# A change to a kernel

A Trainium2 kernel in raw Bass. Each change is traced through the code before it is run; then its result is given, and at the end why.

## The inputs

From the reference program:

~~~python
kernel_name = 'mk_adj_resnorm_d1_adj_r2_74aac1'
_drawn_inputs = setup_inputs
def setup_inputs(seed: int=0):
    np.random.seed(seed)
    _w = jnp.asarray
    def _rec_inputs():
        import jax
        import jax.numpy as jnp
        _gk = jax.random.key(seed)
        x = -9.806e-05 + 1 * jax.random.normal(jax.random.fold_in(_gk, 1), (8192, 128), jnp.float32)
        _w = (1.0 + jnp.arange(8192, dtype=jnp.float32)) ** (-0.5)
        _w = _w / _w.mean()
        _pij = jnp.clip(0.000244141 * _w[:, None] * _w[None, :], 0.0, 1.0)
        _a = jax.random.uniform(jax.random.fold_in(_gk, 2), (8192, 8192)) < _pij
        _a = jnp.logical_or(_a, jnp.eye(8192, dtype=bool))
        _af = _a.astype(jnp.float32)
        _af = _af * jax.random.uniform(jax.random.fold_in(_gk, 3), (8192, 8192), jnp.float32, 0.05, 1)
        adj = _af
        return (x, adj)
    x, adj = _rec_inputs()
    def _L0_gnn_setup():
        import jax, jax.numpy as jnp
        import numpy as np
        def _lap_mul(A, x):
            d = 1.0 / jnp.sqrt(jnp.sum(A, axis=-1))
            return d[:, None] * (A @ (d[:, None] * x))
        key = jax.random.key(seed)
        k1, k2, k3, k4, k5, k6 = jax.random.split(key, 6)
        N, D_IN, D_OUT = (2048, 128, 128)
        x = jax.random.normal(k1, (N, D_IN), dtype=jnp.float32)
        A = jax.random.uniform(k2, (N, N), dtype=jnp.float32)
        s1 = 1.0 / np.sqrt(D_IN)
        W1 = jax.random.uniform(k3, (D_IN, D_OUT), minval=-s1, maxval=s1, dtype=jnp.float32)
        b1 = jax.random.uniform(k4, (D_OUT,), minval=-s1, maxval=s1, dtype=jnp.float32)
        W2 = jax.random.uniform(k5, (D_IN, D_OUT), minval=-s1, maxval=s1, dtype=jnp.float32)
        b2 = jax.random.uniform(k6, (D_OUT,), minval=-s1, maxval=s1, dtype=jnp.float32)
        return {'x': x, 'A': A, 'W1': W1, 'b1': b1, 'W2': W2, 'b2': b2, 'sigma': 1, 'k': 4}
    _L0_gnn_all = _L0_gnn_setup()
    _L0_gnn_in = {k: v for k, v in _L0_gnn_all.items() if k in ('W1', 'b1', 'W2', 'b2')}
    del _L0_gnn_all
    return {'x': x, 'adj': adj, 'L0_gnn_W1': _L0_gnn_in['W1'], 'L0_gnn_b1': _L0_gnn_in['b1'], 'L0_gnn_W2': _L0_gnn_in['W2'], 'L0_gnn_b2': _L0_gnn_in['b2']}
def setup_inputs(seed=0):
    import zlib
    import numpy as np
    out = dict(_drawn_inputs(seed))
    spreads = {}
    factors = {}
    for name, (base, spread) in spreads.items():
        noise = np.random.default_rng([zlib.crc32(name.encode()), seed]).standard_normal(out[name].shape)
        drawn = base * np.exp(spread * noise) if base else spread * noise
        out[name] = jnp.asarray(drawn.astype(out[name].dtype))
    for name, factor in factors.items():
        out[name] = (out[name] * factor).astype(out[name].dtype)
    return out
~~~

## The kernel

This version passes the check below. Parts that the changes do not touch are left out, as marked.

~~~python
import concourse.bass as bass
from concourse import mybir
from contextlib import ExitStack
def resnorm_graph_kernel(nc, x_in, adj_in, w1_in, b1_in, w2_in, b2_in, out):
    fp32 = mybir.dt.float32
    bf16 = mybir.dt.bfloat16
    u32 = mybir.dt.uint32
    fp32r = mybir.dt.float32r
    ALU = mybir.AluOpType
    ACT = mybir.ActivationFunctionType
    X = mybir.AxisListType.X
    ds = bass.ds
    P = 128
    N = P * (x_in.shape[1] // P)
    BLOCKS = N // P
    SB = adj_in.shape[2] // 4
    SUPERS = N // SB
    PER = SB // P
    HALF = PER // 2
    HCOLS = HALF * SB
    BANK = 512
    K = 4
    EPS_DIST, EPS_NORM = 1e-10, 1e-5
    F = P
    SPLIT_FIRST = SUPERS // 2
    LAG = PER + 4
    BEHIND = (BLOCKS - LAG) // 2
    PIECES = 8
    PB = PIECES // HALF
    PCOLS = SB // PB
    PERIOD = 2 * SUPERS
    EARLY = BLOCKS // (2 * SUPERS)
    LATE = SUPERS - EARLY
    SLOTS = 4
    def tri(i):
        return i * (i + 1) // 2
    LOW = tri(SUPERS)
# ... lines 38 to 45 stand in the diff
            down_k = [(ii, k) for ii in range(k + 1, SUPERS)]
            along = [(k + 1, gg) for gg in range(k + 2, SUPERS)] + [(k + 1, k + 1)]
            if len(along) > 2:
# ... lines 49 to 90 left out
    y2_rows = nc.dram_tensor("y2_rows", (N, F), fp32).ap()
    ctx = ExitStack()
    with ctx:
        def sb(name, shape, dt=fp32):
            return ctx.enter_context(nc.sbuf_tensor(name, shape, dt))
        def sem(name):
            return ctx.enter_context(nc.semaphore(name))
        base = (nc.sbuf_base + 31) // 32 * 32
        WORD, ROWS = 4, N * 4
        sb("arena", [P, 6 * N + 3 * SB])
        def at(name, offset, shape, dt=fp32):
            return nc.alloc_sbuf_tensor_at(name, shape, dt, offset=base + offset)
        A, B, C, D, E = (i * ROWS for i in range(5))
# ... lines 104 to 117 left out
        d_rows = at("d_rows", C + 3 * SB * WORD, [BLOCKS, P])
        scores = [at("scores_even", A, [P, N]), at("scores_odd", B, [P, N])]
        z_h = at("z_h", C, [P, N], fp32r)
        z_l = at("z_l", D, [P, N], fp32r)
        quarters = at("quarters", E, [P, HALF, SB])
        lower_quarters = at("lower_quarters", E, [P, HALF, SB], fp32r)
        y2_now = at("y2_now", E + HCOLS * WORD, [P, 2, HALF * F])
        y2_l = at("y2_l", E + HCOLS * WORD, [P, 2, HALF * F], fp32r)
# ... lines 126 to 136 stand in the diff
        UP = len(upper_pieces)
        y_stage = at("y_stage", 6 * ROWS + SB * WORD, [P, 2, HALF * F])
        def tile_half(n, h, start=0, size=HCOLS):
            if parked(n):
                return park[:, h * HCOLS + start:h * HCOLS + start + size]
            at_slot = (RING_NO[n] * 2 + h) % SLOTS * HCOLS + start
            return ring[:, at_slot:at_slot + size]
        def raw_at(v):
            return (2 * len(ring_tiles) - 4 + v) % SLOTS * HCOLS
# ... lines 146 to 151 left out
        def y1_upper(gg, start=0, size=SB):
            return y1_h[gg][:, start:start + size]
        x_res = [y_stage[:, :, :].rearrange("p h n -> p (h n)"), x_y2[:, :]]
        rows_t = at("rows_t", 6 * ROWS, [BLOCKS, 3, P])
        rows_bf = at("rows_bf", 6 * ROWS + 3 * P * WORD, [BLOCKS, 3, P], bf16)
        ident = sb("ident", [P, P])
# ... lines 158 to 162 left out
        b2 = sb("b2", [P, F])
        row_sum = sb("row_sum", [P, BLOCKS])
        d1 = sb("d1", [P, BLOCKS])
        d2 = d1
# ... lines 167 to 170 left out
        near = top_at[:, :, 0:K]
        small = sb("small", [P, 4, PER])
        dist = sb("dist", [P, 2, PER, K])
        stat = sb("stat", [P, 4, PER])
        prod_ps = ctx.enter_context(nc.psum_tensor("prod_ps", [P, 2 * SB], fp32))
        score_ps = ctx.enter_context(nc.psum_tensor("score_ps", [P, 2 * SB], fp32))
        sums_ps = score_ps[:, 0:PER]
        z_ps = score_ps[:, SB:2 * SB]
        def low_ps(p, start=0, size=SB):
            if PRODUCT[p][0] == SUPERS - 1:
                return score_ps[:, SB + start:SB + start + size]
# ... lines 182 to 189 stand in the diff
        s_zeroed = sem("conv_zeroed")
        s_tile = [sem("tile_half0_landed"), sem("tile_half1_landed")]
        s_prod_half = sem("product_halves_done")
        s_y1h = sem("y1_upper_parts_ready")
        s_y1l = sem("y1_lower_parts_ready")
        s_added = sem("products_added")
# ... lines 196 to 221 left out
        s_zl = sem("z_lower_parts_ready")
        s_y2now = [sem("y2_now_half0_landed"), sem("y2_now_half1_landed")]
# ... lines 224 to 226 left out
        s_piece = sem("pieces_multiplied")
        s_y2h = sem("y2_upper_halves_ready")
        s_y2l = sem("y2_lower_halves_ready")
        s_y2late = sem("y2_late_landed")
        s_sqt = sem("sq_transposed")
        s_split = sem("sq_split_steps")
        s_sqst = sem("sq_rows_stored")
        s_sqld = sem("sq_rows_landed")
        s_chunk = sem("score_chunks_in_psum")
        s_evac = sem("score_chunks_copied")
        s_top = sem("tops_ready")
        s_at = sem("tops_located")
        s_dist = sem("distance_steps")
        s_exp = sem("similarity_steps")
        s_deg = sem("degree_steps")
        s_deg_root = sem("degree_roots_ready")
        s_y2 = sem("y2_supers_ready")
# ... lines 244 to 257 stand in the diff
        y2_view = y2_rows.rearrange("(s b p) f -> s p b f", b=PER, p=P)
        b2_row = b2_in.rearrange("(a f) -> a f", a=1)
        block = ctx.enter_context(nc.Block())
        @block.sync
        def _(sp):
            def load_half(tile, ii, gg, h, to, free):
                for s, v in free:
                    sp.wait_ge(s, v)
                if not (isinstance(tile, int) and tile == 0):
                    sp.wait_ge(s_tile[h], tile * 16)
                sp.dma_start(to, adj_in[ds((ii * SUPERS + gg) * 2 + h, 1), :, :].rearrange("a p n -> p (a n)")
                             ).then_inc(s_tile[h], 16)
# ... lines 270 to 302 left out
            def store_group(g):
                sp.wait_ge(s_y2, g + 1)
                sp.dma_start(y2_view[ds(g, 1), :, :, :].rearrange("a p b f -> p (a b) f"),
                             x_y2[:, :].rearrange("p (b f) -> p b f", f=F)).then_inc(s_y2st, 16)
# ... lines 307 to 313 left out
            def load_quarters(w, gg, h):
                for b in range(HALF):
# ... lines 316 to 320 left out
                    source = adj_in[ds(half, 1), :, b * SB:(b + 1) * SB]
# ... lines 322 to 349 left out
            gg = EARLY - 1
            load_quarters(gg * PERIOD + 1, gg, 1)
            store_group(2 * gg)
            next_group(2 * gg + 1)
# ... lines 354 to 395 stand in the diff
        @block.gpsimd
        def _(pool):
            pool.dma_start(w1[:, :], w1_in).then_inc(s_const, 16)
            pool.dma_start(w2[:, :], w2_in).then_inc(s_const, 16)
            pool.dma_start(b1[:, :], b1_in.rearrange("(f a) -> f a", a=1)).then_inc(s_const, 16)
            pool.dma_start(b2[:, :], b2_row.to_broadcast([P, F])).then_inc(s_const, 16)
            nc.gpsimd.memset(ident[:, :], 0.0).then_inc(s_memset, 1)
# ... lines 403 to 417 left out
            def lower_pieces(w):
                for i in range(PIECES):
                    b, at_c = i // PB, ds(i % PB * PCOLS, PCOLS)
# ... lines 421 to 430 left out
            def lower_y2(gg, h):
                pool.wait_ge(s_y2h, gg * 2 + h + 1)
                nc.gpsimd.tensor_tensor(y2_l[:, h, :], y2_now[:, h, :], y2_h[:, h, :].bitcast(fp32),
                                        ALU.subtract).then_inc(s_y2l, 1)
# ... lines 435 to 445 left out
            scale_x(SUPERS - 1)
            pool.wait_ge(s_at, BLOCKS)
# ... lines 448 to 459 stand in the diff
                act.wait_ge(s_sums, ii + 1)
                if ii > 0:
                    act.wait_ge(s_d, ii)
                nc.scalar.activation(small[:, 1, :], sums_ps, ACT.Sqrt).then_inc(s_root, 1)
                nc.scalar.copy(row_sum[:, ii * PER:(ii + 1) * PER], sums_ps).then_inc(s_sums_c, 1)
            def keep_product(p):
                ii = PRODUCT[p][0]
                act.wait_ge(s_prod_half, low_done(p, 1))
                nc.scalar.copy(conv1_t[:, ii * SB:(ii + 1) * SB], low_ps(p)).then_inc(s_low, 1)
            def pre_activation(k):
# ... lines 470 to 472 left out
                nc.scalar.activation(pre_z[:, :], z_ps, ACT.Identity, bias=b1[:, 0:1]).then_inc(s_prez, 1)
# ... lines 474 to 509 left out
            last = SUPERS - 1
# ... lines 511 to 530 left out
            def distance_root(g):
                act.wait_ge(s_dist, g * 2 + 2)
                nc.scalar.activation(dist[:, 0], dist[:, 0], ACT.Sqrt).then_inc(s_exp, 1)
            def similarity(g):
                act.wait_ge(s_exp, g * 2 + 1)
                nc.scalar.activation(dist[:, 1], dist[:, 0], ACT.Exp, scale=-0.5).then_inc(s_exp, 1)
            def degree_root(g):
                act.wait_ge(s_deg, g * 3 + 2)
                nc.scalar.activation(small[:, 1, :], small[:, 0, :], ACT.Sqrt).then_inc(s_deg_root, 1)
            def search(t):
# ... lines 541 to 543 left out
                for q in range(PER // 2):
# ... lines 545 to 558 left out
                    if g >= 0 and t % PER == 1 and q == 2:
                        similarity(g)
                    if g >= 0 and t % PER == 2 and q == 2:
                        degree_root(g)
            for t in range(BLOCKS):
                if t == LAG:
                    upper_y2(0, 0)
                    upper_y2(0, 1)
# ... lines 567 to 578 stand in the diff
                ii = TILE[n][0]
                for h in range(2):
# ... lines 581 to 583 left out
                nc.vector.tensor_tensor(half_sum[:, :], tile_half(n, 0), tile_half(n, 1), ALU.add).then_inc(s_summed, 1)
                dve.wait_ge(s_summed, n + 1)
                nc.vector.tensor_tensor(half_sum[:, :2 * SB], half_sum[:, :2 * SB], half_sum[:, 2 * SB:],
                                        ALU.add).then_inc(s_fold, 1)
                dve.wait_ge(s_fold, n + 1)
                if n == FIRST_OF[ii]:
                    if ii == SUPERS - 1:
                        dve.wait_ge(s_sums, 1)
                    nc.vector.tensor_tensor(acc[ii][:, :], half_sum[:, :SB], half_sum[:, SB:2 * SB],
                                            ALU.add).then_inc(s_acc, 1)
# ... lines 594 to 613 left out
            last = SUPERS - 1
# ... lines 615 to 690 left out
            dve.wait_ge(s_split, 1)
            nc.vector.tensor_copy(rows_bf[:, 0, :], rows_t[:, 1, :]).then_inc(s_split, 1)
            dve.wait_ge(s_split, 2)
            nc.vector.tensor_tensor(rows_t[:, 2, :], rows_t[:, 1, :], rows_bf[:, 0, :],
                                    ALU.subtract).then_inc(s_split, 1)
            dve.wait_ge(s_split, 3)
            nc.vector.tensor_copy(rows_bf[:, 1, :], rows_t[:, 2, :]).then_inc(s_split, 1)
            dve.wait_ge(s_split, 4)
            nc.vector.tensor_tensor(rows_bf[:, 2, :], rows_t[:, 2, :], rows_bf[:, 1, :],
                                    ALU.subtract).then_inc(s_split, 1)
            for count in range(4, SUPERS):
                lower_z(count, split_order[count])
            def top_values(t):
                dve.wait_ge(s_evac, t * PER + PER)
                nc.vector.max(top[:, t, :], scores[t % 2][:, :]).then_inc(s_top, 1)
# ... lines 706 to 716 stand in the diff
                target = conv2_t[:, ds((u % SUPERS) * SB, SB)]
                nc.vector.tensor_tensor(target, target, prod_ps[:, ds((m % 2) * SB, SB)], ALU.add
                                        ).then_inc(s_added, 1)
            def squared_distances(g):
                at = slice(g * PER, (g + 1) * PER)
                nc.vector.scalar_tensor_tensor(dist[:, 0], best[:, at, :], -2.0,
                                               sq[:, at].unsqueeze(2).to_broadcast([P, PER, K]),
                                               ALU.mult, ALU.add).then_inc(s_dist, 1)
            def positive_distances(g):
                dve.wait_ge(s_dist, g * 2 + 1)
                nc.vector.tensor_scalar(dist[:, 0], dist[:, 0], 0.0, EPS_DIST, ALU.max, ALU.add).then_inc(s_dist, 1)
            def keep_similarities(g):
                dve.wait_ge(s_exp, g * 2 + 2)
                nc.vector.tensor_reduce(small[:, 3, :], dist[:, 1], X, ALU.add).then_inc(s_deg, 1)
                nc.vector.tensor_copy(sim[:, g * PER:(g + 1) * PER, :], dist[:, 1])
            def degrees(g):
                dve.wait_ge(s_deg, g * 3 + 1)
                nc.vector.tensor_tensor(small[:, 0, :], small[:, 3, :], row_sum[:, g * PER:(g + 1) * PER],
                                        ALU.add).then_inc(s_deg, 1)
            def inverse_roots(g):
                dve.wait_ge(s_deg_root, g + 1)
                nc.vector.reciprocal(d2[:, g * PER:(g + 1) * PER], small[:, 1, :]).then_inc(s_deg, 1)
            for t in range(BLOCKS):
                g, r = t // PER - 1, t % PER
                top_values(t)
                if g >= 0 and r == 0:
                    positive_distances(g)
                if g >= 0 and r == 1:
                    degrees(g)
                if t % 2 == 1 and t > LAG:
# ... lines 747 to 839 stand in the diff
                pe.wait_ge(s_tile[h], tile * 16 + 16)
                for b in range(HALF):
                    for c in range(SB // BANK):
# ... lines 843 to 850 stand in the diff
                if h == 0:
                    pe.wait_ge(s_y1, gg + 1)
                    if ii < SUPERS - 1 and KEPT_NO[ii, gg] > 1:
                        pe.wait_ge(s_low, KEPT_NO[ii, gg] - 1)
                    if 0 < gg and ii < SUPERS - 1:
                        pe.wait_ge(s_low, KEPT_NO[ii, gg - 1] + 1)
                        for c in range(SB // BANK):
                            nc.tensor.matmul(low_ps(p, c * BANK, BANK), ident[:, :],
# ... lines 859 to 863 left out
            def row_sums(ii):
# ... lines 865 to 867 left out
                for b in range(PER):
                    last = nc.tensor.matmul(sums_ps[:, b:b + 1], acc[ii][:, b * P:(b + 1) * P], ones[:, :],
# ... lines 870 to 885 left out
            def first_layer(k):
# ... lines 887 to 891 left out
                for c in range(SB // BANK):
                    last = nc.tensor.matmul(z_ps[:, c * BANK:(c + 1) * BANK], w1[:, :],
                                            lap_t[:, c * BANK:(c + 1) * BANK], start=True, stop=True)
                last.then_inc(s_zps, 1)
            def squares(k):
# ... lines 897 to 899 left out
                for b in range(PER):
                    last = nc.tensor.matmul(sums_ps[:, b:b + 1], z_sq[:, b * P:(b + 1) * P], ones[:, :],
                                            start=True, stop=True)
                last.then_inc(s_sqps, 1)
            def high_pass(k, j, h, q, i, still, moving):
                v = row_start(k) + j * 2 + h
                for b in range(q * 2, q * 2 + 2):
                    for c in range(SB // BANK):
                        at_ps = (k + 1) % 2 * SB + c * BANK
# ... lines 909 to 950 left out
            def inner_products(t, c):
                for i, (still, moving) in enumerate(((z_h, z_h), (z_h, z_l), (z_l, z_h))):
                    for n in range(c * (SB // BANK), (c + 1) * (SB // BANK)):
                        last = nc.tensor.matmul(score_ps[:, n % 4 * BANK:(n % 4 + 1) * BANK],
# ... lines 955 to 967 left out
            def piece(w, i):
                u, h, b, c = w // 2, w % 2, i // PB, i % PB
                if i == 0:
                    if h == 0:
                        pe.wait_ge(s_added, u + (PROD2 - 1))
                    pe.wait_ge(s_y2l, (w // PERIOD) * 2 + h + 1)
                pe.wait_ge(s_lpiece, w * PIECES + i + 1)
                at_ps = (u + PROD2) % 2 * SB + c * PCOLS
                for n, (still, moving) in enumerate((
                        (y2_h, upper_pieces[i % UP][:, :]), (y2_l, upper_pieces[i % UP][:, :]),
                        (y2_h, lower_quarters[:, b, c * PCOLS:(c + 1) * PCOLS]))):
                    for at_c in range(0, PCOLS, BANK):
                        last = nc.tensor.matmul(prod_ps[:, at_ps + at_c:at_ps + at_c + BANK],
                                                still[:, h, b * F:(b + 1) * F], moving[:, at_c:at_c + BANK],
# ... lines 982 to 1036 stand in the diff
    import concourse.bacc as bacc
    from concourse import mybir as _mybir
    from concourse.bass_utils import run_bass_kernel_spmd as run
# ... lines 1040 to 1057 left out
~~~

## The check

Each version is built for the chip and then run in the instruction-level simulator with its race detector on. The run must end, and the outputs must be finite and agree with the reference within bounds. A version can fail by a data race, a semaphore race, a deadlock, NaN or inf, wrong values, a read of memory that it has not written, or a refusal by the build. The simulator fills memory that was never written with NaN and refuses most reads of bytes that still belong to an earlier tile. The race detector takes semaphore waits and drains, with what follows from them, as order. Queue order serves between TensorE's matmuls and transposes, except in the row-tile case below; on another engine it does not order a compute instruction's write after an earlier compute instruction's read, whatever the distance. It also counts as data races, when nothing orders them, two engines on one PSUM bank and 32-partition quadrant, reads included; two matmuls from different row tiles of one tiling mode into one bank and quadrant; and two Pool instructions in which different Q7 cores both read or both write the same 16 partitions, the cores being counted from each operand's start partition. A wait on an engine's compute instruction covers its earlier compute instructions. Most reads of SBUF or PSUM bytes last written under another tensor's name are refused, padding included.

## Change 1, to the kernel above

~~~diff
--- before.py
+++ after.py
@@ -38,8 +38,22 @@
     HIGH = LOW - SUPERS
     TILES1 = SUPERS * SUPERS
     PROD2 = LOW + HIGH
-    TILE_OF = TILES1 - LOW
-    TILE_LATE = TILE_OF - BEHIND
+    LAGGED = EARLY * SUPERS - BEHIND
+    RAW_SLOTS, UPPER_SLOTS = 6, 4
+    UNITS_OF = PER // 2
+    SPLIT_TILES = (0, 1, 2, 3)
+    UNITS = [(i, EARLY * SUPERS - LAGGED + i - (EARLY - 1) * SUPERS, EARLY - 1, k, i > 0)
+             for i in range(LAGGED) for k in range(UNITS_OF)]
+    UNITS += [(LAGGED + g, g, EARLY + j, k, j in SPLIT_TILES)
+              for g in range(SUPERS) for j in range(LATE) for k in range(UNITS_OF)]
+    SPLIT_UNITS = [u for u, unit in enumerate(UNITS) if unit[4]]
+    SPLIT_NO = {u: n for n, u in enumerate(SPLIT_UNITS)}
+    GROUP_UNITS = LATE * UNITS_OF
+    LAG_UNITS = LAGGED * UNITS_OF
+    def group_unit(u):
+        return (u - LAG_UNITS) // GROUP_UNITS, (u - LAG_UNITS) % GROUP_UNITS
+    Y2_SPLIT_AT = {min(6 + 2 * j, LAG_UNITS - 8 + j) if j < LATE - 1 else LAG_UNITS - 6: j for j in SPLIT_TILES}
+    Y2_SPLIT_NO = {j: n for n, (u, j) in enumerate(sorted(Y2_SPLIT_AT.items()))}
     def first_reading():
         tiles = [(0, gg) for gg in range(1, SUPERS)] + [(0, 0)]
         for k in range(SUPERS - 1):
@@ -126,11 +140,19 @@
         x_y2 = at("x_y2", E + (HCOLS + SB) * WORD, [P, SB])
         neg_half_sq = at("neg_half_sq", E + (HCOLS + 2 * SB) * WORD, [P, N // 4], bf16)
         conv2_t = at("conv2_t", E + ROWS, [P, N])
-        y2_late = at("y2_late", A, [P, LATE * SB])
-        near_sum, total_t, row_out, row_sq = (
-            at(f"late{i}", A + (LATE + i) * SB * WORD, [P, SB]) for i in range(4))
-        gathered = [at(f"gathered{i}", B + i * PER * K * F * WORD, [P, PER * K * F]) for i in range(2)]
-        late_ring = at("late_ring", C, [P, 2 * 2 * HCOLS])
+        y2_late = at("y2_late", D + LATE * SB * WORD, [P, LATE * SB])
+        y2_late_l = at("y2_late_l", D + LATE * SB * WORD, [P, LATE * SB], fp32r)
+        y2_late_h = at("y2_late_h", D, [P, LATE * SB], fp32r)
+        y2_lagged = at("y2_lagged", E + (HCOLS + 2 * SB) * WORD, [P, SB])
+        total_t = at("total_t", E + (HCOLS + 2 * SB) * WORD, [P, SB])
+        row_out = at("row_out", E + (HCOLS + 3 * SB) * WORD, [P, SB])
+        gathered = [at(f"gathered{i}", B + i * PER * K * F * WORD, [P, K, PER * F]) for i in range(2)]
+        raw_at_unit = [E, *(C + i * 2 * SB * WORD for i in range(4)), E + 2 * SB * WORD]
+        unit_raw = [at(f"unit_raw{i}", raw_at_unit[i], [P, 2 * SB]) for i in range(RAW_SLOTS)]
+        unit_lower = [at(f"unit_lower{i}", raw_at_unit[i], [P, 2 * SB], fp32r) for i in range(RAW_SLOTS)]
+        unit_upper = [at(f"unit_upper{i}", A + i * 2 * SB * WORD, [P, 2 * SB], fp32r) for i in range(UPPER_SLOTS)]
+        halves = at("halves", 6 * ROWS, [P, PER, 6])
+        mean_var = at("mean_var", 6 * ROWS + PER * 6 * WORD, [P, PER, 2])
         y2_h = at("y2_h", 6 * ROWS, [P, 2, HALF * F], fp32r)
         upper_pieces = [at(f"upper_piece{i}", (6 * ROWS + SB * WORD if i < 2 else E + (HCOLS + 3 * SB) * WORD)
                            + i % 2 * PCOLS * WORD, [P, PCOLS], fp32r) for i in range(4)]
@@ -182,8 +204,7 @@
             at_ps = KEPT_NO[PRODUCT[p]] % 2 * SB + start
             return prod_ps[:, at_ps:at_ps + size]
         rows_ps = score_ps[0:BLOCKS, BANK:BANK + P]
-        turned_ps = score_ps[:, 0:SB]
-        dense_ps = score_ps[:, SB:2 * SB]
+        dense_ps = [score_ps[:, i * SB:(i + 1) * SB] for i in range(2)]
         s_const = sem("const_landed")
         s_x = sem("x_landed")
         s_memset = sem("constants_set")
@@ -244,14 +265,26 @@
         s_y2st = sem("y2_stored")
         s_xg = sem("x_group_landed")
         s_gath = [sem("gathered_even"), sem("gathered_odd")]
+        s_unit = [sem(f"late_unit{i}_landed") for i in range(RAW_SLOTS)]
+        s_uup = sem("late_upper_units_ready")
+        s_uused = sem("late_upper_units_multiplied")
+        s_ulow = sem("late_lower_units_ready")
+        s_udone = sem("late_units_done")
+        s_y2lh = sem("y2_late_upper_parts_ready")
+        s_y2ll = sem("y2_late_lower_parts_ready")
         s_wgt = sem("gathered_weighted")
+        s_nhalf = sem("near_pairs_added")
         s_nsum = sem("near_sums_ready")
         s_turn = sem("near_sums_turned")
-        s_tot = sem("totals_ready")
         s_dense = sem("dense_in_psum")
-        s_norm = sem("norm_steps")
-        s_var = sem("variances_summed")
+        s_xb = sem("x_and_b2_added")
+        s_rows = sem("rows_before_norm")
+        s_half_stats = sem("half_row_stats")
+        s_stats = sem("row_stats")
+        s_eps = sem("variances_ready")
         s_nroot = sem("norm_roots_ready")
+        s_scale = sem("norm_scales_ready")
+        s_shift = sem("norm_shifts_ready")
         s_done = sem("rows_done")
         s_xres = [sem("x_res_even"), sem("x_res_odd")]
         s_out = sem("out_stored")
@@ -354,42 +387,48 @@
             with sp.Fori(gg * SUPERS + 1, BEHIND) as q:
                 for h in range(2):
                     load_quarters(q * 2 + h, gg, h)
-            sp.wait_ge(s_piece, 2 * BEHIND * PIECES)
-            sp.dma_start(y2_now[:, :, :].rearrange("p h (b f) -> p (h b) f", f=F),
-                         y2_view[EARLY - 1:EARLY, :, :, :].rearrange("a p b f -> p (a b) f")).then_inc(s_y2now[0], 16)
-            def late_half(m, ii, gg, h, slot_no):
-                load_half(m + TILE_LATE, ii, gg, h, late_ring[:, ds(slot_no * (2 * HCOLS) + h * HCOLS, HCOLS)],
-                          [(s_prod_half, m * 2 - 3 + h - 2 * BEHIND)])
-            sp.wait_ge(s_chunk, BLOCKS * PER)
-            with sp.Fori(BEHIND % SUPERS, SUPERS) as ii:
-                m = ii + (PROD2 + (EARLY - 1) * SUPERS)
-                for h in range(2):
-                    late_half(m, ii, EARLY - 1, h, m % 2)
-            store_group(SUPERS - 1)
-            sp.wait_ge(s_y2st, 16 * SUPERS)
-            sp.wait_ge(s_at, BLOCKS)
-            sp.dma_start(y2_late[:, :].rearrange("p (s b f) -> p s b f", f=F, b=PER),
-                         y2_view[EARLY:SUPERS].rearrange("s p b f -> p s b f")).then_inc(s_y2late, 16)
-            def late_tile(ii, j):
-                for h in range(2):
-                    late_half(ii * LATE + j + (PROD2 + EARLY * SUPERS), ii, EARLY + j, h, j % 2)
-            def load_x(g, p):
-                sp.dma_start(x_res[p], x_in[:, ds(g * SB, SB)]).then_inc(s_xres[p], 16)
+            def load_unit(u):
+                q, ii, gg, k, split = UNITS[u]
+                if u >= RAW_SLOTS:
+                    sp.wait_ge(s_udone, u - RAW_SLOTS + 1)
+                source = adj_in[(ii * SUPERS + gg) * 2 + k // 2:(ii * SUPERS + gg) * 2 + k // 2 + 1, :,
+                                k % 2 * 2 * SB:(k % 2 + 1) * 2 * SB]
+                sp.dma_start(unit_raw[u % RAW_SLOTS][:, :], source.rearrange("a p n -> p (a n)")
+                             ).then_inc(s_unit[u % RAW_SLOTS], 16)
+            def load_late(first, last):
+                sp.dma_start(y2_late[:, (first - EARLY) * SB:(last - EARLY) * SB].rearrange("p (s b f) -> p s b f", f=F, b=PER),
+                             y2_view[first:last].rearrange("s p b f -> p s b f")).then_inc(s_y2late, 16)
+            def load_x(g):
+                if g >= 2:
+                    sp.wait_ge(s_rows, g - 1)
+                sp.dma_start(x_res[g % 2], x_in[:, g * SB:(g + 1) * SB]).then_inc(s_xres[g % 2], 16)
             def store(g):
                 sp.wait_ge(s_done, g + 1)
-                sp.dma_start(out[:, ds(g * SB, SB)], row_out[:, :]).then_inc(s_out, 16)
-            load_x(0, 0)
-            load_x(1, 1)
-            with sp.Fori(0, 2) as ii:
-                for j in range(LATE):
-                    late_tile(ii, j)
-            with sp.Fori(1, SUPERS // 2) as q:
-                for p in range(2):
-                    for j in range(LATE):
-                        late_tile(q * 2 + p, j)
-                        if j == 0:
-                            store(q * 2 + p - 2)
-                            load_x(q * 2 + p, p)
+                sp.dma_start(out[:, g * SB:(g + 1) * SB], row_out[:, :]).then_inc(s_out, 16)
+            sp.wait_ge(s_piece, (2 * BEHIND - 1) * PIECES + PIECES // 2)
+            load_unit(0)
+            sp.wait_ge(s_chunk, BLOCKS * PER - 1)
+            sp.dma_start(y2_lagged[:, :].rearrange("p (b f) -> p b f", f=F),
+                         y2_view[EARLY - 1:EARLY, :, :, :].rearrange("a p b f -> p (a b) f")).then_inc(s_y2now[0], 16)
+            sp.wait_ge(s_chunk, BLOCKS * PER)
+            for u in range(1, RAW_SLOTS - 1):
+                load_unit(u)
+            sp.wait_ge(s_piece, 2 * BEHIND * PIECES)
+            load_unit(RAW_SLOTS - 1)
+            load_late(EARLY, SUPERS - 1)
+            load_x(0)
+            for u in range(RAW_SLOTS, len(UNITS)):
+                if u == 11:
+                    store_group(SUPERS - 1)
+                if u == 13:
+                    sp.wait_ge(s_y2st, 16 * SUPERS)
+                    load_late(SUPERS - 1, SUPERS)
+                    load_x(1)
+                g, k = group_unit(u)
+                if g >= 2 and k == 2:
+                    store(g - 2)
+                    load_x(g)
+                load_unit(u)
             store(SUPERS - 2)
             store(SUPERS - 1)
             sp.wait_ge(s_out, 16 * SUPERS)
@@ -448,12 +487,13 @@
             pool.wait_ge(s_y2st, 16 * SUPERS)
             for g in range(SUPERS):
                 if g >= 2:
-                    pool.wait_ge(s_nsum, g - 1)
-                for j in range(PER * K):
-                    nc.gpsimd.indirect_dma_start(
-                        gathered[g % 2][:, j * F:(j + 1) * F], None, y2_rows,
-                        bass.IndirectOffsetOnAxis(ap=near[:, g * PER + j // K, j % K:j % K + 1], axis=0)
-                    ).then_inc(s_gath[g % 2], 16)
+                    pool.wait_ge(s_turn, g - 1)
+                for k in range(K):
+                    for b in range(PER):
+                        nc.gpsimd.indirect_dma_start(
+                            gathered[g % 2][:, k, b * F:(b + 1) * F], None, y2_rows,
+                            bass.IndirectOffsetOnAxis(ap=near[:, g * PER + b, k:k + 1], axis=0)
+                        ).then_inc(s_gath[g % 2], 16)
         @block.scalar
         def _(act):
             def root(ii):
@@ -567,12 +607,56 @@
                     for i in range(PB):
                         upper_piece(0, i)
                 search(t)
-            distance_root(SUPERS - 1)
-            similarity(SUPERS - 1)
-            degree_root(SUPERS - 1)
-            with act.Fori(0, SUPERS) as g:
-                act.wait_ge(s_norm, g * 8 + 7)
+            def upper_unit(u):
+                n = SPLIT_NO[u]
+                act.wait_ge(s_unit[u % RAW_SLOTS], (u // RAW_SLOTS + 1) * 16)
+                if n < UPPER_SLOTS:
+                    act.wait_ge(s_at, BLOCKS - 1)
+                else:
+                    act.wait_ge(s_uused, n - UPPER_SLOTS + 1)
+                    act.wait_ge(s_ulow, n - UPPER_SLOTS + 1)
+                nc.scalar.copy(unit_upper[n % UPPER_SLOTS][:, :], unit_raw[u % RAW_SLOTS][:, :]).then_inc(s_uup, 1)
+            def upper_late(j):
+                act.wait_ge(s_y2late, 16 if j < LATE - 1 else 32)
+                nc.scalar.copy(y2_late_h[:, j * SB:(j + 1) * SB], y2_late[:, j * SB:(j + 1) * SB]).then_inc(s_y2lh, 1)
+            def weight(g, first, last):
+                if first == 0:
+                    act.wait_ge(s_gath[g % 2], (g // 2 + 1) * 16 * PER * K)
+                for n in range(first, min(last, PER * K)):
+                    b, k = n // K, n % K
+                    rows = gathered[g % 2][:, k, b * F:(b + 1) * F]
+                    w = nc.scalar.mul(rows, rows, sim[:, g * PER + b, k:k + 1])
+                    if n == PER * K - 1:
+                        w.then_inc(s_wgt, 1)
+            def norm_root(g):
+                act.wait_ge(s_eps, g + 1)
                 nc.scalar.activation(stat[:, 2, :], stat[:, 1, :], ACT.Sqrt).then_inc(s_nroot, 1)
+            def normalize(g):
+                act.wait_ge(s_shift, g + 1)
+                for b in range(PER):
+                    rows = row_out[:, b * F:(b + 1) * F]
+                    last = nc.scalar.activation(rows, rows, ACT.Identity, bias=stat[:, 0, b:b + 1], scale=stat[:, 3, b:b + 1])
+                last.then_inc(s_done, 1)
+            for u in range(len(UNITS)):
+                if u == UNITS_OF + UPPER_SLOTS:
+                    distance_root(SUPERS - 1)
+                    similarity(SUPERS - 1)
+                    degree_root(SUPERS - 1)
+                if u in SPLIT_NO:
+                    upper_unit(u)
+                if u in Y2_SPLIT_AT:
+                    upper_late(Y2_SPLIT_AT[u])
+                g, k = group_unit(u)
+                if g >= 0:
+                    at_n = (k if g > 0 else k - 3) * 3
+                    if 0 <= at_n < PER * K:
+                        weight(g, at_n, at_n + 3)
+                if g >= 1 and k == 9:
+                    norm_root(g - 1)
+                if g >= 1 and k == 11:
+                    normalize(g - 1)
+            norm_root(SUPERS - 1)
+            normalize(SUPERS - 1)
         @block.vector
         def _(dve):
             def sum_tile(n):
@@ -706,11 +790,11 @@
             def top_places(t):
                 dve.wait_ge(s_top, t + 1)
                 nc.vector.max_index(top_at[:, t, :], top[:, t, :], scores[t % 2][:, :]).then_inc(s_at, 1)
-            def follow(pair, late=False):
+            def follow(pair):
                 u = pair - LAG // 2
                 m = u + PROD2
-                if late:
-                    dve.wait_ge(s_prod_half, m * 2 + (2 - 2 * BEHIND))
+                if u >= BEHIND:
+                    dve.wait_ge(s_udone, (u - BEHIND + 1) * UNITS_OF)
                 else:
                     dve.wait_ge(s_piece, u * (2 * PIECES) + 2 * PIECES)
                 dve.wait_ge(s_added, m)
@@ -747,93 +831,112 @@
                     if t == LAG + 1:
                         dve.wait_ge(s_zeroed, 1)
                     follow(t // 2)
+                if t == BLOCKS - 1:
+                    dve.wait_ge(s_top, t + 1)
+                    squared_distances(t // PER)
+                    positive_distances(t // PER)
                 top_places(t)
                 if g >= 0 and r == 0:
                     keep_similarities(g)
                 if g >= 0 and r == 1:
                     inverse_roots(g)
-                if r == PER - 1:
+                if r == PER - 1 and t < BLOCKS - 1:
                     dve.wait_ge(s_top, t + 1)
                     squared_distances(t // PER)
-            positive_distances(SUPERS - 1)
+            dve.wait_ge(s_at, BLOCKS)
             keep_similarities(SUPERS - 1)
             degrees(SUPERS - 1)
-            inverse_roots(SUPERS - 1)
-            with dve.Fori(BLOCKS // 2, EARLY * SUPERS + LAG // 2) as pair:
-                follow(pair, True)
-            def late_sums(g, q, p):
-                rows = gathered[p][:, :].rearrange("p (b k f) -> p b k f", k=K, f=F)
-                dve.wait_ge(s_gath[p], (q + 1) * (16 * PER * K))
+            def lower_unit(u):
+                n = SPLIT_NO[u]
+                dve.wait_ge(s_uup, n + 1)
+                nc.vector.tensor_tensor(unit_lower[u % RAW_SLOTS][:, :], unit_raw[u % RAW_SLOTS][:, :],
+                                        unit_upper[n % UPPER_SLOTS][:, :].bitcast(fp32), ALU.subtract).then_inc(s_ulow, 1)
+            def lower_late(j):
+                dve.wait_ge(s_y2lh, Y2_SPLIT_NO[j] + 1)
+                at_j = slice(j * SB, (j + 1) * SB)
+                nc.vector.tensor_tensor(y2_late_l[:, at_j], y2_late[:, at_j], y2_late_h[:, at_j].bitcast(fp32),
+                                        ALU.subtract).then_inc(s_y2ll, 1)
+            def pair_near(g):
+                dve.wait_ge(s_wgt, g + 1)
+                rows = gathered[g % 2]
+                nc.vector.tensor_tensor(rows[:, 0:2, :], rows[:, 0:2, :], rows[:, 2:4, :], ALU.add).then_inc(s_nhalf, 1)
+            def sum_near(g):
+                dve.wait_ge(s_nhalf, g + 1)
+                rows = gathered[g % 2]
+                nc.vector.tensor_tensor(rows[:, 0, :], rows[:, 0, :], rows[:, 1, :], ALU.add).then_inc(s_nsum, 1)
+            def totals(g):
+                dve.wait_ge(s_turn, g + 1)
+                if g > 0:
+                    dve.wait_ge(s_dense, g)
+                at_ps = (EARLY * SUPERS + g) % 2 * SB
+                nc.vector.tensor_tensor(total_t[:, :], conv2_t[:, g * SB:(g + 1) * SB], prod_ps[:, at_ps:at_ps + SB],
+                                        ALU.add).then_inc(s_added, 1)
+            def add_b2(g):
+                dve.wait_ge(s_xres[g % 2], (g // 2 + 1) * 16)
+                x3 = x_res[g % 2].rearrange("p (b f) -> p b f", f=F)
+                nc.vector.tensor_tensor(x3, x3, b2[:, :].unsqueeze(1).to_broadcast([P, PER, F]), ALU.add).then_inc(s_xb, 1)
+            def rows_of(g):
+                dve.wait_ge(s_dense, g + 1)
+                dve.wait_ge(s_xb, g + 1)
+                if g > 0:
+                    dve.wait_ge(s_out, g * 16)
                 for b in range(PER):
-                    w = nc.vector.tensor_tensor(
-                        rows[:, b], rows[:, b],
-                        sim[:, ds(g * PER + b, 1), :].rearrange("p a k -> p (a k)").unsqueeze(2).to_broadcast([P, K, F]),
-                        ALU.mult)
-                w.then_inc(s_wgt, 1)
-                dve.wait_ge(s_wgt, g + 1)
-                if not (isinstance(g, int) and g == 0):
-                    dve.wait_ge(s_turn, g)
-                nc.vector.tensor_reduce(near_sum[:, :].rearrange("p (b f) -> p b f", f=F),
-                                        rows.rearrange("p b k f -> p b f k"), X, ALU.add).then_inc(s_nsum, 1)
-            def totals(g):
-                dve.wait_ge(s_prod_half, g * (2 * LATE) + 2 * (PROD2 + EARLY * SUPERS + LATE - BEHIND))
-                nc.vector.tensor_tensor(conv2_t[:, ds(g * SB, SB)], conv2_t[:, ds(g * SB, SB)],
-                                        prod_ps[:, ds((g % 2) * SB, SB)], ALU.add).then_inc(s_added, 1)
-                dve.wait_ge(s_added, g + (PROD2 + EARLY * SUPERS + 1))
-                dve.wait_ge(s_turn, g + 1)
-                if not (isinstance(g, int) and g == 0):
-                    dve.wait_ge(s_dense, g)
-                nc.vector.tensor_tensor(total_t[:, :], turned_ps, conv2_t[:, ds(g * SB, SB)],
-                                        ALU.add).then_inc(s_tot, 1)
-            def finish(g, q, p):
-                at = ds(g * PER, PER)
-                out3 = row_out[:, :].rearrange("p (b f) -> p b f", f=F)
-                sq3 = row_sq[:, :].rearrange("p (b f) -> p b f", f=F)
-                n = [0]
-                def step(ins):
-                    n[0] += 1
-                    ins.then_inc(s_norm, 1)
-                    dve.wait_ge(s_norm, g * 8 + n[0])
-                x3 = x_res[p][:, :].rearrange("p (b f) -> p b f", f=F)
-                dve.wait_ge(s_xres[p], q * 16 + 16)
-                nc.vector.tensor_tensor(x3, x3, b2[:, :].unsqueeze(1).to_broadcast([P, PER, F]), ALU.add
-                                        ).then_inc(s_norm, 1)
-                n[0] = 1
-                dve.wait_ge(s_dense, g + 1)
-                if not (isinstance(g, int) and g == 0):
-                    dve.wait_ge(s_out, g * 16)
-                step(nc.vector.tensor_tensor(out3, dense_ps.rearrange("p (b f) -> p b f", f=F),
-                                             d2[:, at].unsqueeze(2).to_broadcast([P, PER, F]), ALU.mult))
-                step(nc.vector.tensor_tensor(row_out[:, :], row_out[:, :], x_res[p][:, :], ALU.add))
-                step(nc.vector.tensor_reduce(stat[:, 0, :], out3, X, ALU.add))
-                nc.vector.scalar_tensor_tensor(out3, stat[:, 0, :].unsqueeze(2).to_broadcast([P, PER, F]), -1.0 / F,
-                                               out3, ALU.mult, ALU.add).then_inc(s_norm, 1)
-                dve.wait_ge(s_norm, g * 8 + 5)
-                nc.vector.tensor_tensor(row_sq[:, :], row_out[:, :], row_out[:, :], ALU.mult).then_inc(s_norm, 1)
-                dve.wait_ge(s_norm, g * 8 + 6)
-                nc.vector.tensor_reduce(stat[:, 0, :], sq3, X, ALU.add).then_inc(s_var, 1)
-                dve.wait_ge(s_var, g + 1)
-                nc.vector.tensor_scalar(stat[:, 1, :], stat[:, 0, :], 1.0 / F, EPS_NORM, ALU.mult,
-                                        ALU.add).then_inc(s_norm, 1)
+                    at_b = slice(b * F, (b + 1) * F)
+                    last = nc.vector.scalar_tensor_tensor(row_out[:, at_b], dense_ps[g % 2][:, at_b],
+                                                          d2[:, g * PER + b:g * PER + b + 1], x_res[g % 2][:, at_b],
+                                                          ALU.mult, ALU.add)
+                last.then_inc(s_rows, 1)
+            def half_stats(g):
+                dve.wait_ge(s_rows, g + 1)
+                for b in range(PER):
+                    last = nc.vector.bn_stats(halves[:, b, :], row_out[:, b * F:(b + 1) * F])
+                last.then_inc(s_half_stats, 1)
+            def row_stats(g):
+                dve.wait_ge(s_half_stats, g + 1)
+                for b in range(PER):
+                    last = nc.vector.bn_aggr(mean_var[:, b, :], halves[:, b, :])
+                last.then_inc(s_stats, 1)
+                dve.wait_ge(s_stats, g + 1)
+                nc.vector.tensor_scalar(stat[:, 1, :], mean_var[:, :, 1], 1.0, EPS_NORM, ALU.mult, ALU.add).then_inc(s_eps, 1)
+            def norm_scales(g):
                 dve.wait_ge(s_nroot, g + 1)
-                nc.vector.reciprocal(stat[:, 3, :], stat[:, 2, :]).then_inc(s_norm, 1)
-                dve.wait_ge(s_norm, g * 8 + 8)
-                nc.vector.tensor_tensor(out3, out3, stat[:, 3, :].unsqueeze(2).to_broadcast([P, PER, F]),
-                                        ALU.mult).then_inc(s_done, 1)
-            dve.wait_ge(s_added, PROD2 + EARLY * SUPERS)
-            late_sums(0, 0, 0)
-            totals(0)
-            late_sums(1, 0, 1)
-            finish(0, 0, 0)
-            totals(1)
-            with dve.Fori(1, SUPERS // 2) as q:
-                late_sums(q * 2, q, 0)
-                finish(q * 2 - 1, q - 1, 1)
-                totals(q * 2)
-                late_sums(q * 2 + 1, q, 1)
-                finish(q * 2, q, 0)
-                totals(q * 2 + 1)
-            finish(SUPERS - 1, SUPERS // 2 - 1, 1)
+                nc.vector.reciprocal(stat[:, 3, :], stat[:, 2, :]).then_inc(s_scale, 1)
+                dve.wait_ge(s_scale, g + 1)
+                nc.vector.scalar_tensor_tensor(stat[:, 0, :], mean_var[:, :, 0], -1.0, stat[:, 3, :],
+                                               ALU.mult, ALU.mult).then_inc(s_shift, 1)
+            for u in range(len(UNITS)):
+                if u in SPLIT_NO:
+                    lower_unit(u)
+                if u == UNITS_OF:
+                    inverse_roots(SUPERS - 1)
+                if u in Y2_SPLIT_AT:
+                    lower_late(Y2_SPLIT_AT[u])
+                g, k = group_unit(u)
+                if u % UNITS_OF == UNITS_OF - 1 and UNITS_OF <= u < LAG_UNITS + UNITS_OF:
+                    follow(u // UNITS_OF - 1 + BEHIND + LAG // 2)
+                if g >= 0 and k == 12:
+                    pair_near(g)
+                if g >= 0 and k == 13:
+                    sum_near(g)
+                if g >= 1:
+                    if k == 1:
+                        add_b2(g - 1)
+                    if k == 3:
+                        totals(g - 1)
+                    if k == 6:
+                        rows_of(g - 1)
+                    if k == 7:
+                        half_stats(g - 1)
+                    if k == 8:
+                        row_stats(g - 1)
+                    if k == 10:
+                        norm_scales(g - 1)
+            add_b2(SUPERS - 1)
+            totals(SUPERS - 1)
+            rows_of(SUPERS - 1)
+            half_stats(SUPERS - 1)
+            row_stats(SUPERS - 1)
+            norm_scales(SUPERS - 1)
         @block.tensor
         def _(pe):
             def half_product(place, tile, h, stationary, moving, start, stop):
@@ -843,8 +946,6 @@
                         last = nc.tensor.matmul(place(c * BANK), stationary(b), moving(b * SB + c * BANK),
                                                 start=start and b == 0, stop=stop and b == HALF - 1)
                 last.then_inc(s_prod_half, 1)
-            def late_ps(m):
-                return lambda at_c: prod_ps[:, ds((m % 2) * SB + at_c, BANK)]
             def low_half(p, h):
                 ii, gg = PRODUCT[p]
                 n = TILE_NO[ii, gg]
@@ -982,55 +1083,86 @@
                                                 start=h == 0 and b == 0 and n == 0,
                                                 stop=h == 1 and b == HALF - 1 and n == 2)
                 last.then_inc(s_piece, 1)
-            def late_follow(pair, h):
-                m = pair + (PROD2 - LAG // 2)
-                if h == 0:
-                    pe.wait_ge(s_added, m - 1)
-                half_product(late_ps(m), m + TILE_LATE, h, lambda b: y2_now[:, h, b * F:(b + 1) * F],
-                             lambda at: late_ring[:, ds((m % 2) * (2 * HCOLS) + h * HCOLS + at, BANK)],
-                             h == 0, h == 1)
-            pe.wait_ge(s_split, 1)
-            pe.wait_ge(s_sqld, 64)
-            pe.wait_ge(s_zl, SUPERS)
             for t in range(BLOCKS):
                 search(t)
-            pe.wait_ge(s_y2now[0], 16 * (EARLY + 1))
-            with pe.Fori(BLOCKS // 2, EARLY * SUPERS + LAG // 2) as q:
-                for p in range(2):
-                    late_follow(q, p)
+            def unit_pass(u, still, moving, first, last):
+                q, k = UNITS[u][0] + BEHIND, UNITS[u][3]
+                for b in range(2):
+                    for c in range(SB // BANK):
+                        at_ps = q % 2 * SB + c * BANK
+                        ins = nc.tensor.matmul(prod_ps[:, at_ps:at_ps + BANK], still[:, (k * 2 + b) * F:(k * 2 + b + 1) * F],
+                                               moving[:, b * SB + c * BANK:b * SB + (c + 1) * BANK],
+                                               start=first and b == 0, stop=last and b == 1)
+                return ins
+            def place_free(u):
+                if UNITS[u][3] == 0 and (UNITS[u][0] < LAGGED or UNITS[u][2] == EARLY):
+                    pe.wait_ge(s_added, PROD2 + BEHIND + UNITS[u][0] - 1)
+                    return True
+                return False
+            def raw_unit(u):
+                q, ii, gg, k, split = UNITS[u]
+                first = place_free(u)
+                pe.wait_ge(s_unit[u % RAW_SLOTS], (u // RAW_SLOTS + 1) * 16)
+                if q < LAGGED:
+                    pe.wait_ge(s_y2now[0], 16 * (EARLY + 1))
+                    still = y2_lagged
+                else:
+                    pe.wait_ge(s_y2late, 16 if gg < SUPERS - 1 else 32)
+                    still = y2_late[:, (gg - EARLY) * SB:(gg - EARLY + 1) * SB]
+                unit_pass(u, still, unit_raw[u % RAW_SLOTS], first, q < LAGGED and k == UNITS_OF - 1).then_inc(s_udone, 1)
+            def y2_parts(u):
+                q, ii, gg, k, split = UNITS[u]
+                if q < LAGGED:
+                    return [y[:, :, :].rearrange("p h n -> p (h n)") for y in (y2_h, y2_l)]
+                at_j = slice((gg - EARLY) * SB, (gg - EARLY + 1) * SB)
+                return y2_late_h[:, at_j], y2_late_l[:, at_j]
+            def upper_passes(u):
+                n, gg = SPLIT_NO[u], UNITS[u][2]
+                first = place_free(u)
+                pe.wait_ge(s_uup, n + 1)
+                if gg >= EARLY:
+                    pe.wait_ge(s_y2ll, Y2_SPLIT_NO[gg - EARLY] + 1)
+                y_h, y_l = y2_parts(u)
+                unit_pass(u, y_h, unit_upper[n % UPPER_SLOTS], first, False)
+                unit_pass(u, y_l, unit_upper[n % UPPER_SLOTS], False, False).then_inc(s_uused, 1)
+            def lower_pass(u):
+                pe.wait_ge(s_ulow, SPLIT_NO[u] + 1)
+                unit_pass(u, y2_parts(u)[0], unit_lower[u % RAW_SLOTS], False,
+                          UNITS[u][0] < LAGGED and UNITS[u][3] == UNITS_OF - 1).then_inc(s_udone, 1)
             def turn(g):
                 pe.wait_ge(s_nsum, g + 1)
-                if not (isinstance(g, int) and g == 0):
-                    pe.wait_ge(s_tot, g)
                 for b in range(PER):
-                    last = nc.tensor.matmul(turned_ps[:, b * P:(b + 1) * P], near_sum[:, b * F:(b + 1) * F],
-                                            ident[:, :], start=True, stop=True)
+                    at_ps = (EARLY * SUPERS + g) % 2 * SB + b * P
+                    last = nc.tensor.matmul(prod_ps[:, at_ps:at_ps + P], gathered[g % 2][:, 0, b * F:(b + 1) * F],
+                                            ident[:, :], start=False, stop=True)
                 last.then_inc(s_turn, 1)
             def dense(g):
-                pe.wait_ge(s_tot, g + 1)
-                if not (isinstance(g, int) and g == 0):
-                    pe.wait_ge(s_norm, g * 8 - 6)
+                pe.wait_ge(s_added, PROD2 + EARLY * SUPERS + g + 1)
+                if g == 0:
+                    pe.wait_ge(s_evac, BLOCKS * PER)
+                if g >= 2:
+                    pe.wait_ge(s_rows, g - 1)
                 for b in range(PER):
-                    last = nc.tensor.matmul(dense_ps[:, b * F:(b + 1) * F], total_t[:, b * P:(b + 1) * P],
+                    last = nc.tensor.matmul(dense_ps[g % 2][:, b * F:(b + 1) * F], total_t[:, b * P:(b + 1) * P],
                                             w2[:, :], start=True, stop=True)
                 last.then_inc(s_dense, 1)
-            def late_products(ii, after_first):
-                pe.wait_ge(s_added, ii + (PROD2 + EARLY * SUPERS - 1))
-                for j in range(LATE):
-                    m = ii * LATE + j + (PROD2 + EARLY * SUPERS)
-                    for h in range(2):
-                        half_product(late_ps(ii), m + TILE_LATE, h,
-                                     lambda b: y2_late[:, j * SB + (h * HALF + b) * F:j * SB + (h * HALF + b + 1) * F],
-                                     lambda at: late_ring[:, (j % 2 * 2 + h) * HCOLS + at:(j % 2 * 2 + h) * HCOLS + at + BANK],
-                                     j == 0 and h == 0, j == LATE - 1 and h == 1)
-                    if j == 0 and after_first:
-                        dense(ii - 1)
-                turn(ii)
-            pe.wait_ge(s_y2late, 16)
-            late_products(0, False)
-            late_products(1, True)
-            with pe.Fori(2, SUPERS) as ii:
-                late_products(ii, True)
+            ahead = 0
+            for u in range(len(UNITS)):
+                if u not in SPLIT_NO:
+                    raw_unit(u)
+                else:
+                    reach = UNITS_OF + UPPER_SLOTS if u == UNITS_OF else u + 2
+                    for v in range(max(u, ahead), min(reach, len(UNITS))):
+                        if v not in SPLIT_NO:
+                            break
+                        upper_passes(v)
+                        ahead = v + 1
+                    lower_pass(u)
+                g, k = group_unit(u)
+                if g >= 0 and k == GROUP_UNITS - 1:
+                    turn(g)
+                if g >= 1 and k == 1:
+                    dense(g - 1)
             dense(SUPERS - 1)
 def kernel(x, adj, L0_gnn_W1, L0_gnn_b1, L0_gnn_W2, L0_gnn_b2):
     import numpy as np
~~~

### Trace

1. Hunks in order.
 - Constants: `LAGGED`, `UNITS`, `SPLIT_NO`, `group_unit`, `Y2_SPLIT_AT`.
 - Buffers: `y2_late*`, `y2_lagged`, `total_t`, `row_out`, `gathered`, six raw unit slots, four upper slots, `halves`, `mean_var`.
 - `turned_ps` goes and `dense_ps` becomes two halves of `score_ps`.
 - Semaphores: unit, norm and near-sum ones are added.
 - Sync: late loads by units, `y2_lagged`, late y2, x and stores.
 - Pool: gathers in k-major order.
 - Scalar: upper copies, weighting, roots, normalize.
 - Vector: `follow`, the earlier last distances, lower parts, sums, bn statistics.
 - Tensor: `late_ps` and `late_follow` go, three waits before the search go, unit passes arrive, and `turn` and `dense` change.

2. Numbers. N=8192, SB=1024, SUPERS=8, PER=8, HALF=4, BLOCKS=64, LAG=12, BEHIND=26, EARLY=LATE=4, LAGGED=6, UNITS_OF=4. Units 0..23 are lagged (ii 2..7, gg 3) and 24..151 are eight groups of 16. Units 0..3 are raw, and `SPLIT_NO[u]=u-4` for the rest. The late y2 splits happen at u=6, 8, 10, 18.

3. Space, in 4 KiB pieces. A is 0..8, B 8..16, C 16..24, D 24..32, E 32..40, `conv2_t` 40..48, tail 48..51. Raw slots are 32..34, 16..24 and 34..36. Upper slots are 0..8, gathered 8..16, `y2_late_h` 24..28, `y2_late` 28..32, `y2_lagged` and `total_t` 38..39, `row_out` 39..40. The arena does not grow.

4. Does `load_unit(0)` overwrite quarters still in use? It waits for `s_piece` at 51*8+4=412, so pieces 0..3 of w=51 (b=0,1) are done. Slot 5 (b=2,3) waits for 416. Slots 1..4 on `z_h` wait for `s_chunk` 512. These hold.

5. Upper slots on `scores_even`: `s_at` at 63 covers t=62, the last even reader. Later copies wait on `s_uused` and `s_ulow` at n-3, which covers both readers of the slot. Raw reload waits for `s_udone` u-5. The slots are sound.

6. `y2_lagged` lies on `neg_half_sq` and waits only for `s_chunk` 511 of 512. Does chunk 512 still read those rows? The lines that read `neg_half_sq` are left out, so this stays open. It is safe only if the row matmuls of a pair of chunks are issued together before the pair's first chunk ends.

7. Deadlock at the start of the late part? Vector waits in `keep_similarities(7)` for `s_exp` 16, given by scalar at u=8. Scalar needs units 6 and 7, hence `s_udone` 1 and 2, which are raw tensor units and need no vector step then. `upper_late(0)` needs the DMA issued after slot 5. `inverse_roots(7)` runs at u=4, then `s_y2` 8 lets `store_group(7)` go at u=11. No cycle.

8. Bank reuse. Tensor runs `upper_passes(8)` at u=7 and waits `s_added` PROD2+27, given by `follow` at vector u=7 after `s_udone` 4. `lower_pass(3)` is replaced by raw unit 3, already done. Unit 24 waits PROD2+31, given at vector u=23. Unit 56 waits PROD2+33, which `totals(0)` gives at u=43. Two banks pairs alternate correctly.

9. Near sums. For g=0, the weights run at k=3..13, 32 products, and `pair_near` at k=12 waits `s_wgt`; scalar at k=13 needs lower parts four units back only. For g>0 they end at k=10. `turn` uses start=False on the bank pair of group g, where bits are set by the group's own matmuls, so it adds. The PSUM page of the Trainium skill states that rule.

10. Norm tail. `dense(g-1)` at k=1 waits for `totals(g-1)` from vector k=3, which needs raw and upper units only six and four behind. `rows_of` waits `s_out`, whose store is issued at sync k=2. `load_x` waits `s_rows`. `stat` and `mean_var` rewrites follow `s_out`, hence `s_done`. bn statistics read SBUF fp32 of 128 elements and give mean and variance. These close.

11. Two DMAs on `s_y2late`: the second is issued after `s_udone` 7, which follows `s_uup` 4, which follows scalar's wait for 16. Ordered. `s_y2now[0]` reaches 80 as before.

12. The removed waits: `pe.wait_ge(s_split, 1)`, `pe.wait_ge(s_sqld, 64)`, `pe.wait_ge(s_zl, SUPERS)`, all directly before `for t in range(BLOCKS): search(t)`. That loop stays. Did they serve only the late part? No. `s_sqld` at 64 says the square rows have landed in `neg_half_sq`. `s_zl` at 8 says vector's `lower_z` parts of `z_l` are ready, and `inner_products` streams `(z_h, z_l)` and `(z_l, z_h)`. `s_split` at 1 comes from the step that fills `rows_t[:, 1]`, presumably out of `rows_ps`, in bank 1 of `score_ps`, which `search` overwrites.

13. Is any of them put back? No added line waits on `s_zl`, `s_sqld` or `s_split`; the hunk offsets leave no other changed lines. Vector runs `lower_z(4..7)` after the split steps, and the rows still go to DRAM and back, while tensor may enter `search(0)` after its transposes. Nothing printed orders tensor's reads of `z_l` behind vector's writes, nor its read of the square rows behind the DMA, nor its write of bank 1 behind the evacuation. The body of `search` is left out and could hold a wait, but a full wait there would have made the three lines idle.

14. Weighing. The late units, slots, banks and counts hold together. The missing waits strike at t=0, far earlier than anything new. The forecast is an unordered access between tensor and vector or the row DMA, with a refusal for stale bytes in `neg_half_sq` or `z_l` as the nearest rival; the margin for a pass is a wait hidden in the omitted lines.

Verdict before the run: it fails with a data race (chance of passing: 35 in 100).

### Result

The version read memory that it had not written, or went out of bounds.

~~~text
RuntimeError: Attempt to read data for sbuf tensor neg_half_sq_87 (id: 45) accessed memory that's potentially conflicting with
  - lower_ring_69 (line 116, 
~~~

## Why change 1 failed

Another version passed the same check. Against the failing version:

~~~diff
--- before.py
+++ after.py
@@ -1083,6 +1083,8 @@
                                                 start=h == 0 and b == 0 and n == 0,
                                                 stop=h == 1 and b == HALF - 1 and n == 2)
                 last.then_inc(s_piece, 1)
+            pe.wait_ge(s_sqld, 64)
+            pe.wait_ge(s_zl, SUPERS)
             for t in range(BLOCKS):
                 search(t)
             def unit_pass(u, still, moving, first, last):
@@ -1134,7 +1136,7 @@
                 for b in range(PER):
                     at_ps = (EARLY * SUPERS + g) % 2 * SB + b * P
                     last = nc.tensor.matmul(prod_ps[:, at_ps:at_ps + P], gathered[g % 2][:, 0, b * F:(b + 1) * F],
-                                            ident[:, :], start=False, stop=True)
+                                            ident[:, :], start=False, stop=b % (PER // 2) == PER // 2 - 1)
                 last.then_inc(s_turn, 1)
             def dense(g):
                 pe.wait_ge(s_added, PROD2 + EARLY * SUPERS + g + 1)
~~~

The change deletes three tensor waits that stood directly before `for t in range(BLOCKS): search(t)`: `pe.wait_ge(s_split, 1)`, `pe.wait_ge(s_sqld, 64)` and `pe.wait_ge(s_zl, SUPERS)`. The search loop stays. `s_sqld`, named `sq_rows_landed`, told the tensor engine that the square rows had landed in `neg_half_sq`. Without it the first search reads `neg_half_sq` while those bytes were last written under an earlier name. The message says this: the read of `neg_half_sq_87` meets `lower_ring_69`. The rule is the check's own, that most reads of bytes last written under another tensor's name are refused.

Hunk 1 restores `s_sqld` at 64 and `s_zl` at 8. The `s_sqld` line cures the reported fault, because it holds the read of `neg_half_sq` until the DMA's completion count is full. `s_zl` restores the same protection for `z_l`, whose lower parts vector writes; no run shows that fault alone. `s_split` is not restored, and that version passes, so the check did not need it.

Hunk 2 sets `stop` in `turn` only on the last matmul of each PSUM bank, where the failing version set it on every one. `turn` neither reads nor writes `neg_half_sq`, so this hunk has no part in the reported fault. No run shows whether the old flags would have failed the check.

A chip is exposed too: the tensor engine could take stale bytes as row terms of the scores. The DMA page says data has landed only at the full semaphore count, and the architecture page that engines synchronize only through semaphores.

The trace in hindsight. Steps 12 and 13 found the cause. Step 14 went wrong in the ranking: it chose "an unordered access between tensor and vector or the row DMA" and put the refusal for stale bytes second. It did not ask what the early read would meet. `neg_half_sq` lies at `E + (HCOLS + 2 * SB) * WORD`, in memory reused under several names, and the check refuses most reads of bytes last written under another name. If tensor runs ahead of the rows' DMA, that refusal comes at the read, before any later write could be paired with it.

Step 12 also counted `s_split` among the needed waits, on a "presumably"; the passing version omits it. `s_sqld` at 64 could cover it if the stored rows derive from that step.

Step 6 left `y2_lagged` after `s_chunk` 511 open. The passing version keeps that wait, so the checker found no fault there. Step 9 looked at `start=False` in `turn` but not at `stop=True`, which the passing version changes, so the statement in step 14 that the late part holds together is not confirmed for that line.

To carry over. When a change removes waits that stand before a loop it keeps, list what each wait published to that loop. If the awaited bytes were reused under another tensor's name and the reader runs ahead of their writer, expect the stale-read refusal before a race report.
